# A change to a kernel

A Trainium2 kernel in raw Bass. Each change is traced through the code before it is run; then its result is given, and at the end why.

## The inputs

The reference program's inputs, by name, type and shape:

~~~text
L0_attn_x: float32 [2, 2048, 256]
L0_attn_Wq: float32 [256, 256]
L0_attn_Wk: float32 [256, 256]
L0_attn_Wv: float32 [256, 256]
L0_attn_Wg: float32 [256, 256]
L0_attn_Wo: float32 [256, 256]
L0_attn_Wb: float32 [256, 16]
L0_attn_Wa: float32 [256, 16]
L0_attn_dt_bias: float32 [16]
L0_attn_A_log: float32 [16]
L0_attn_norm_w: float32 [16]
L0_ffn_w_gate: int32 [768, 256]
L0_ffn_w_up: int32 [768, 256]
L0_ffn_w_down: int32 [256, 768]
L1_attn_Lambda_real: float32 [128]
L1_attn_Lambda_imag: float32 [128]
L1_attn_C_real: float32 [256, 128]
L1_attn_C_imag: float32 [256, 128]
L1_attn_param_D: float32 [256]
L1_attn_gamma: float32 [256]
L1_attn_beta: float32 [256]
L1_ffn_weights: float32 [256, 256]
L1_ffn_scale: float32 [256]
L1_ffn_bias: float32 [256]
~~~

## The kernel

This version passes the check below. Parts that the changes do not touch are left out, as marked.

~~~python
from contextlib import ExitStack
import concourse.bass as bass
from concourse import mybir
F32 = mybir.dt.float32
F32R = mybir.dt.float32r
I32 = mybir.dt.int32
ALU = mybir.AluOpType
ACT = mybir.ActivationFunctionType
AX_X = mybir.AxisListType.X
P = 128
DM = 256
KD = DM // P
# ... lines 13 to 17 left out
NT = 32
TB = 16
NBLK = NT // BLK
# ... lines 21 to 38 left out
def bcast_mid(ap, n):
    return ap.unsqueeze(1).to_broadcast([ap.shape[0], n, ap.shape[1]])
# ... lines 41 to 46 left out
def build(nc, io):
    ctx = ExitStack()
    with ctx:
# ... lines 50 to 53 left out
        B = Box()
        B.io = io
        B.nc = nc
        B.psum = ctx.enter_context(nc.psum_tensor("psum", [P, 4096], F32))[:]
        B.bank = [B.psum[:, 512 * i:512 * i + 512] for i in range(8)]
        B.X_sb = sb("X", NT * DM)
        B.X = B.X_sb[:].rearrange("p (t d) -> p t d", t=NT)
        B.stats = sb("ln_stats", 6 * BLK)
        B.mean_var = sb("ln_mean_var", 2 * NT)
        B.MV = B.mean_var[:].rearrange("p (t two) -> p t two", two=2)
        B.rstd, B.shift = sb("ln_rstd", NT), sb("ln_shift", NT)
        B.minus_half = sb("minus_half", NT)
        B.consts = sb("consts", N_CONST)
        c = B.consts
        B.ident, B.upto, B.after, B.head_diag, B.flip = (c[:, i * P:(i + 1) * P] for i in range(5))
        B.seen, B.unseen = c[:, 5 * P:5 * P + 32], c[:, 5 * P + 32:5 * P + 64]
        B.parity, B.block_rows = c[:, 5 * P + 64:5 * P + 66], c[:, 5 * P + 66:5 * P + 70]
        B.pair_diag, B.row_group = c[:, 5 * P + 70:5 * P + 102], c[:, 5 * P + 102:6 * P + 102]
        B.qk_eps, B.o_eps = c[:, 6 * P + 102:6 * P + 103], c[:, 6 * P + 103:6 * P + 104]
        B.ident_sb, B.group_sb = sb("ident_r", P), sb("row_group_r", P)
        B.ident_r, B.group_r = (x[:].bitcast(F32R) for x in (B.ident_sb, B.group_sb))
        B.w_gate = sb("w_gate", KD * HID)
        B.w_up = sb("w_up", KD * HID)
        B.w_down = sb("w_down", MH * DM)
        B.w_bin = sb("w_bin", KD * DM)
        B.pow_re = sb("pow_re", P + 1)
        B.pow_im = sb("pow_im", P + 1)
        B.neg_pow_im = sb("neg_pow_im", P + 1)
        B.into_re = sb("into_re", P)
        B.into_im = sb("into_im", P)
        B.C_re = sb("C_re", DM)
        B.C_im = sb("C_im", DM)
        B.step_im_neg = sb("step_im_neg", 1)
        B.step_diag, B.step_diag_neg = sb("step_diag", P), sb("step_diag_neg", P)
        B.taps_dram = nc.dram_tensor("taps_scratch", (DM, 2 * P), F32, kind="Internal")
        B.P_dram = nc.dram_tensor("within_scratch", (NT, 65536), F32, kind="Internal")
        B.T_dram = nc.dram_tensor("inverse_scratch", (NT, 65536), F32, kind="Internal")
        B.xT_dram = nc.dram_tensor("turned_scratch", (KD, P * NT * P), F32, kind="Internal")
        B.g_dram = nc.dram_tensor("decay_scratch", (2, NT * NH * P), F32, kind="Internal")
        B.eg_dram = nc.dram_tensor("faded_scratch", (NT, NH * P), F32, kind="Internal")
        B.Kd_dram = nc.dram_tensor("key_scratch", (NT, P * DM), F32, kind="Internal")
        S = Box()
        S.phase = sem("phase_end")
        S.dve, S.pool, S.act = sem("dve_own"), sem("pool_own"), sem("act_own")
# ... lines 98 to 127 left out
        B.X2, B.MV2, B.rows = made["late"].X2, made["late"].MV2, made["late"].rows
        B.rstd2, B.shift2, B.U, B.N2 = made["late"].rstd2, made["late"].shift2, made["late"].U, made["late"].N2
# ... lines 130 to 133 left out
        B.gates_xn, B.ffn_xn, B.binary_xn = made["gates"].xn, made["ffn"].xn, made["binary"].xn
# ... lines 135 to 177 left out
    S.consts_in = sem("consts_in")
    S.x_in = [sem(f"x_in{b}") for b in range(NBLK)]
    S.raw_in = [sem(f"raw_in{i}") for i in range(4)]
    S.out = sem("out_done")
def first_memory(M, take):
    ffn_memory(M, take)
    M.raw = [take("raw_gate", KD * HID), take("raw_up", KD * HID), take("raw_down", MH * DM), take("raw_bin", KD * DM)]
def start_sync(e, B, M, S, run):
    io = B.io
    e.dma_start(B.consts[:], io["consts"]).then_inc(S.consts_in, 16)
    for b in range(NBLK):
        for q in range(4):
            rows = bass.AP(tensor=io["x"].tensor, offset=((q % 2) * 2048 + (q // 2) * 32 + BLK * b * 64) * DM, ap=[[DM, 32], [64 * DM, BLK], [1, DM]])
            e.dma_start(B.X[32 * q:32 * q + 32, BLK * b:BLK * b + BLK, :], rows).then_inc(S.x_in[b], 16)
# ... lines 192 to 221 left out
def first_stats(v, own, B, S, run, b, j):
    if run == 0 and j == 0:
        v.wait_ge(S.x_in[b], 64)
    i = tile_stats(v, own, B, B.X, B.MV, BLK * b + j)
# ... lines 226 to 231 left out
def row_factors(g, own, B, MV, t0, t1):
    rstd, shift = B.rstd[:, t0:t1], B.shift[:, t0:t1]
    g.tensor_scalar(shift, MV[:, t0:t1, 0], -1.0, None, ALU.mult)
    own.seq(g.tensor_scalar(rstd, MV[:, t0:t1, 1], 1e-5, None, ALU.add))
    own.seq(g.tensor_tensor(rstd, rstd, B.minus_half[:, t0:t1], ALU.pow))
    return g.tensor_tensor(shift, shift, rstd, ALU.mult)
def tile_stats(v, own, B, X, MV, t):
    s = B.stats[:, 6 * (t % BLK):6 * (t % BLK) + 6]
    own.seq(v.bn_stats(s, X[:, t, :]))
    return v.bn_aggr(MV[:, t, :], s)
def normalize(v, B, dst, X, MV, t):
    return v.tensor_scalar(dst, X[:, t, :], MV[:, t, 0:1], B.rstd[:, t:t + 1], ALU.subtract, ALU.mult)
def ffn_sems(S, sem):
    S.xn, S.xt_ps, S.xt_hi, S.xt_lo = sem("f_xn"), sem("f_xt_ps"), sem("f_xt_hi"), sem("f_xt_lo")
    S.gate_mm, S.up_mm, S.silu = sem("f_gate_mm"), sem("f_up_mm"), sem("f_silu")
    S.hid, S.hid_hi, S.hid_lo = sem("f_hid"), sem("f_hid_hi"), sem("f_hid_lo")
    S.out_mm, S.x_new = sem("f_out_mm"), sem("f_x_new")
    S.f_stats, S.f_rstd, S.f_done, S.w_ready = sem("f_stats"), sem("f_rstd"), sem("f_done"), sem("f_w_ready")
    S.f_new = sem("f_new")
def ffn_memory(M, take):
    M.xn = take("xn", BLK * DM)
    M.XT = [[[take(f"XT{s}{hl}{k}", 512) for k in range(KD)] for hl in range(2)] for s in range(2)]
    M.H = [[take(f"H{s}{hl}", MH * 512) for hl in range(2)] for s in range(2)]
    M.silu = [take(f"silu{i}", 512) for i in range(3)]
    M.hid = [take(f"hid{i}", 512) for i in range(3)]
# ... lines 257 to 318 left out
def ffn_scalar(a, own, B, M, S, run):
    blocks = 0 if run == 0 else NBLK
    base = MH * blocks
    def rows(b):
# ... lines 323 to 327 left out
        block_rows(a, B, B.X, M.xn, b).then_inc(S.xn, 1)
# ... lines 329 to 341 left out
    for b in range(2):
        a.wait_ge(S.f_new, blocks + b + 1)
        if run == 0:
# ... lines 345 to 347 left out
            block_rows(a, B, B.X, B.gates_xn[b], b).then_inc(S.a_xn, 1)
        else:
            block_rows(a, B, B.X, B.binary_xn[b], b).then_inc(S.b_xn, 1)
def ffn_vector(v, own, B, M, S, run):
# ... lines 352 to 358 left out
    def gate_up(b, m):
        n = MH * b + m
        v.wait_ge(S.silu, base + n + 1)
        v.wait_ge(S.up_mm, base + n + 1)
        if n >= 3:
            v.wait_ge(S.hid_lo, base + n - 2)
        v.tensor_tensor(M.hid[n % 3], M.silu[n % 3], B.bank[2 + n % 2][:], ALU.mult).then_inc(S.hid, 1)
        v.wait_ge(S.hid, base + n + 1)
        if b >= 2 and m == 0:
            v.wait_ge(S.out_mm, tiles + BLK * (b - 1))
        v.tensor_copy(M.H[b % 2][0][:, m * 512:(m + 1) * 512].bitcast(F32R), M.hid[n % 3]).then_inc(S.hid_hi, 1)
        if m >= 2 and b + AHEAD < NBLK:
            first_stats(v, own, B, S, run, b + AHEAD, m - 2)
        if run == 0 and n == MH * (NBLK - 2):
            v.wait_ge(S.raw_in[3], 16)
            own.seq(v.tensor_scalar(M.raw[3], M.raw[3], 0.0, 2.0, ALU.is_ge, ALU.mult))
            v.tensor_scalar(B.w_bin[:], M.raw[3], -1.0, None, ALU.add)
    def down(b):
        for j in range(BLK):
            t = BLK * b + j
            v.wait_ge(S.out_mm, tiles + t + 1)
            v.scalar_tensor_tensor(out=B.X[:, t, :], in0=B.bank[6 + t % 2][:, 0:DM], scalar=0.5 / (127.0 * 127.0),
                                   in1=B.X[:, t, :], op0=ALU.mult, op1=ALU.add).then_inc(S.x_new, 1)
            v.wait_ge(S.x_new, tiles + t + 1)
            i = tile_stats(v, own, B, B.X, B.MV, t)
        i.then_inc(S.f_done, 1)
    ffn_order(gate_up, nothing, turn, down)
def ffn_gpsimd(g, own, B, M, S, run):
    blocks = 0 if run == 0 else NBLK
    base = MH * blocks
    def new_factors(b):
        g.wait_ge(S.f_done, blocks + b + 1)
        row_factors(g, own, B, B.MV, BLK * b, BLK * b + BLK).then_inc(S.f_new, 1)
    def gate_up(b, m):
        n = MH * b + m
        hi, lo = (M.H[b % 2][hl][:, m * 512:(m + 1) * 512] for hl in range(2))
        g.wait_ge(S.hid_hi, base + n + 1)
        g.tensor_tensor(lo.bitcast(F32R), M.hid[n % 3], hi, ALU.subtract).then_inc(S.hid_lo, 1)
        if m == 1 and b + 2 < NBLK:
            first_factors(g, own, B, S, run, b + 2)
        if m == MH - 1 and b > 0:
            new_factors(b - 1)
    ffn_order(gate_up, nothing, nothing, nothing)
    new_factors(NBLK - 1)
def scaled_rows(a, B, X, dst, t):
    return a.activation(dst, X[:, t, :], ACT.Identity, bias=B.shift[:, t:t + 1], scale=B.rstd[:, t:t + 1])
def block_rows(a, B, X, dst, b):
    for j in range(BLK):
        i = scaled_rows(a, B, X, dst[:, j * DM:(j + 1) * DM], BLK * b + j)
    return i
STATS_LAG, ROOT_LAG, ROWS_LAG, FLIP_LAG = 2, 3, 4, 5
FLIPPED = 2 * (NBLK - FLIP_LAG)
def two(ap):
    return ap.rearrange("p (q d) -> p q d", q=2)
def both_of(ap, k):
    return ap[:, k:NT:TB, :]
def moved_stats(v, own, B, S, b):
    v.wait_ge(S.late_in[b], 64 + 128)
    for t in (2 * b, 2 * b + 1, TB + 2 * b, TB + 2 * b + 1):
        i = tile_stats(v, own, B, B.X2, B.MV2, t)
    i.then_inc(S.m_stats, 1)
def moved_factors(g, own, B, S, b):
    mean, var = (B.MV2[:, :, i].rearrange("p (q t) -> p q t", q=2)[:, :, 2 * b:2 * b + 2] for i in range(2))
    rstd, shift, half = (x.rearrange("p (q t) -> p q t", q=2)[:, :, 2 * b:2 * b + 2] for x in (B.rstd2, B.shift2, B.minus_half[:]))
    g.wait_ge(S.m_stats, b + 1)
    g.tensor_scalar(shift, mean, -1.0, None, ALU.mult)
    own.seq(g.tensor_scalar(rstd, var, 1e-5, None, ALU.add))
    own.seq(g.tensor_tensor(rstd, rstd, half, ALU.pow))
    g.tensor_tensor(shift, shift, rstd, ALU.mult).then_inc(S.m_rstd, 1)
def input_rows(a, B, S, k):
    a.wait_ge(S.m_rstd, k // 2 + 1)
    if k >= 2:
        a.wait_ge(S.n_flip, k - 1)
    for q in range(2):
        t = q * TB + k
        i = a.activation(B.N2[k % 2][:, q * DM:(q + 1) * DM], B.X2[:, t, :], ACT.Identity, bias=B.shift2[:, t:t + 1], scale=B.rstd2[:, t:t + 1])
    i.then_inc(S.n_xn, 1)
def input_flip(pe, B, S, k):
    pe.wait_ge(S.n_xn, k + 1)
    if k >= 2:
        pe.wait_ge(S.n_gamma, k - 1)
    pe.matmul(B.bank[6 + k % 2][:], B.flip, B.N2[k % 2], start=True, stop=True).then_inc(S.n_flip, 1)
# ... lines 441 to 450 stand in the diff
    S.b_clip, S.b_x, S.b_weights, S.rows_in = sem("b_clip"), sem("b_x"), sem("b_weights"), sem("rows_in")
    S.late_in = S.x_in
def late_memory(M, take):
    M.X2 = take("X", NT * DM).rearrange("p (t d) -> p t d", t=NT)
    M.MV2 = take("mean_var", 2 * NT).rearrange("p (t two) -> p t two", two=2)
    M.rstd2, M.shift2 = take("rstd", NT), take("shift", NT)
    M.U = take("U", NT * DM).rearrange("p (t d) -> p t d", t=NT)
    M.N2 = [take(f"N2{i}", 2 * DM) for i in range(2)]
    M.rows = [take(f"{n}_row", DM) for n in ("scale", "bias", "gamma", "beta")]
def binary_memory(M, take):
    M.Y = [take(f"Y{i}", 2 * DM) for i in range(4)]
    M.xn = [take(f"xn{i}", BLK * DM) for i in range(2)]
    M.XT = [[take(f"XT{s}{k}", 512) for k in range(KD)] for s in range(3)]
def binary_tensor(pe, B, M, S, run):
    blocks, pairs = run * NBLK, run * NT // 2
    def turn(b):
        pe.wait_ge(S.b_xn, blocks + b + 1)
        for k in range(KD):
            if blocks + b > 0:
                pe.wait_ge(S.b_xt, 2 * (blocks + b - 1) + k + 1)
            for j in range(BLK):
                i = pe.transpose(B.bank[4 + k][:, j * P:(j + 1) * P], M.xn[b % 2][:, j * DM + k * P:j * DM + (k + 1) * P], B.ident)
            i.then_inc(S.b_xt_ps, 1)
    def project(b):
        pe.wait_ge(S.b_xt, 2 * (blocks + b) + 2)
        pe.wait_ge(S.b_weights, 1)
        for h in range(2):
            p = 2 * b + h
            if p >= 4:
                pe.wait_ge(S.b_clip, pairs + p - 3)
            o = B.bank[p % 4]
            for j in range(2):
                for k in range(KD):
                    i = pe.matmul(o[:, j * DM:(j + 1) * DM], M.XT[b % 3][k][:, (2 * h + j) * P:(2 * h + j + 1) * P],
                                  B.w_bin[:, k * DM:(k + 1) * DM], start=(k == 0), stop=(k == KD - 1))
            i.then_inc(S.b_mm, 1)
    turn(0)
    turn(1)
    for b in range(NBLK):
        if run == 0 and b >= FLIP_LAG:
            input_flip(pe, B, S, 2 * (b - FLIP_LAG))
            input_flip(pe, B, S, 2 * (b - FLIP_LAG) + 1)
        project(b)
        if b + 2 < NBLK:
            turn(b + 2)
def binary_scalar(a, own, B, M, S, run):
    blocks, pairs = run * NBLK, run * NT // 2
    X = B.X if run == 0 else B.X2
    def norm(b):
        if run == 1:
            a.wait_ge(S.b_rstd, b + 1)
        block_rows(a, B, X, M.xn[b % 2], b).then_inc(S.b_xn, 1)
    def keep(b):
        for k in range(KD):
            a.wait_ge(S.b_xt_ps, 2 * (blocks + b) + k + 1)
            if b >= 3:
                a.wait_ge(S.b_mm, pairs + 2 * (b - 2))
            a.activation(M.XT[b % 3][k], B.bank[4 + k][:], ACT.Copy).then_inc(S.b_xt, 1)
    if run == 1:
        norm(0)
        norm(1)
    for b in range(NBLK):
        keep(b)
        if b + 2 < NBLK:
            norm(b + 2)
        if run == 0 and b >= ROWS_LAG:
            input_rows(a, B, S, 2 * (b - ROWS_LAG))
            input_rows(a, B, S, 2 * (b - ROWS_LAG) + 1)
def binary_vector(v, own, B, M, S, run):
    pairs = run * NT // 2
    def stats(b):
        for t in range(BLK * b, BLK * b + BLK):
            i = tile_stats(v, own, B, B.X2, B.MV2, t)
        i.then_inc(S.b_stats, 1)
    def weights():
        scale_row, bias_row = B.rows[0], B.rows[1]
        v.wait_ge(S.rows_in, 64)
        for k in range(KD):
            w = B.w_bin[:, k * DM:(k + 1) * DM]
            i = v.scalar_tensor_tensor(out=w, in0=w, scalar=0.5, in1=scale_row, op0=ALU.mult, op1=ALU.mult)
        i.then_inc(S.b_weights, 1)
        own.seq(v.tensor_scalar(bias_row, bias_row, 0.5, None, ALU.mult))
    def clip(b):
        for p in (2 * b, 2 * b + 1):
            v.wait_ge(S.b_mm, pairs + p + 1)
            if p >= 4:
                v.wait_ge(S.b_x, pairs + p - 3)
            y = M.Y[p % 4]
# ... lines 539 to 544 stand in the diff
        for b in range(3):
            stats(b)
    for b in range(NBLK):
        if run == 1 and b + 3 < NBLK:
            stats(b + 3)
# ... lines 550 to 556 stand in the diff
    X = B.X if run == 0 else B.X2
    pairs = run * NT // 2
    def factors(b):
        g.wait_ge(S.b_stats, b + 1)
        row_factors(g, own, B, B.MV2, BLK * b, BLK * b + BLK).then_inc(S.b_rstd, 1)
    if run == 1:
        for b in range(3):
            factors(b)
    for b in range(NBLK):
        if run == 1 and b + 3 < NBLK:
# ... lines 567 to 579 stand in the diff
        for r, name in zip(B.rows, ("scale", "bias", "gamma", "beta")):
            e.dma_start(r, all_rows(B.io[name], DM)).then_inc(S.rows_in, 16)
        for b in range(NBLK):
            e.wait_ge(S.b_x, pairs + 2 * (b + 1))
            for q in range(4):
                for odd in range(2):
                    t, to = (q % 2) * TB + 2 * b, 64 * odd + 32 * (q // 2)
                    src = B.X[32 * q:32 * q + 32, BLK * b + odd:BLK * b + BLK:2, :]
                    e.dma_start(B.X2[to:to + 32, t:t + 2, :], src).then_inc(S.late_in[b], 16)
        return
    out = B.io["out"].rearrange("(t p) d -> p t d", p=P)
    for b in range(NBLK):
        e.wait_ge(S.b_x, pairs + 2 * (b + 1))
        e.dma_start(out[:, BLK * b:BLK * b + BLK, :], B.X2[:, BLK * b:BLK * b + BLK, :]).then_inc(S.out, 16)
def taps_sems(S, sem):
    S.lam_in = sem("lam_in")
    S.lam_curves, S.lam_parts, S.lam_mm = sem("lam_curves"), sem("lam_parts"), sem("lam_mm")
    S.taps_ready, S.taps_out = sem("taps_ready"), sem("taps_out")
def taps_memory(M, take):
    M.lam, M.Craw, M.work = take("lam", 2), take("Craw", 2 * DM), take("work", 24)
    M.tmp, M.ctmp = take("tmp", 2 * P), take("ctmp", 2 * DM)
def taps_load(e, B, M, S):
    io = B.io
    e.dma_start(M.lam[:, 0:1], io["lam_re"].rearrange("(n a) -> n a", a=1)).then_inc(S.lam_in, 16)
    e.dma_start(M.lam[:, 1:2], io["lam_im"].rearrange("(n a) -> n a", a=1)).then_inc(S.lam_in, 16)
    e.dma_start(M.Craw[:, 0:DM], io["C_re"]).then_inc(S.lam_in, 16)
    e.dma_start(M.Craw[:, DM:], io["C_im"]).then_inc(S.lam_in, 16)
    e.dma_start(M.work[:, 16:18], io["param_D"]).then_inc(S.lam_in, 16)
def taps_store(e, B, M, S):
    e.wait_ge(S.taps_ready, KD)
    e.dma_start(B.taps_dram.ap().rearrange("(k p) n -> p k n", p=P), M.taps).then_inc(S.taps_out, 16)
def taps_exponents(a, own, M, S):
    a.wait_ge(S.lam_in, 80)
    own.seq(a.activation(M.work[:, 0:2], M.lam, ACT.Exp))
    a.activation(M.work[:, 2:3], M.work[:, 0:1], ACT.Exp, scale=-1.0).then_inc(S.lam_curves, 1)
def taps_sines(a, M, S):
    a.wait_ge(S.lam_parts, 1)
    a.activation(M.work[:, 5:6], M.work[:, 4:5], ACT.Sin)
    a.activation(M.work[:, 6:7], M.work[:, 4:5], ACT.Sin, scale=0.5).then_inc(S.lam_curves, 1)
def taps_keep_powers(a, B, S):
    a.wait_ge(S.lam_mm, 1)
    a.activation(B.into_re[:], B.bank[6][:, 0:P], ACT.Copy)
    a.activation(B.into_im[:], B.bank[6][:, P:2 * P], ACT.Copy)
def taps_turn_powers(pe, B, S):
    pe.wait_ge(S.lam_parts, 2)
    pe.transpose(B.bank[6][:, 0:P], B.pow_re[:, 0:P], B.ident)
    pe.transpose(B.bank[6][:, P:2 * P], B.pow_im[:, 0:P], B.ident).then_inc(S.lam_mm, 1)
def taps_products(pe, B, S):
    pe.wait_ge(S.lam_parts, 3)
    for k in range(KD):
        o = B.bank[7][:, k * P:(k + 1) * P]
        pe.matmul(o, B.C_re[:, k * P:(k + 1) * P], B.pow_re[:, 0:P], start=True, stop=False)
        i = pe.matmul(o, B.C_im[:, k * P:(k + 1) * P], B.neg_pow_im[:, 0:P], start=False, stop=True)
    i.then_inc(S.lam_mm, 1)
def taps_angle(v, own, B, M, S):
    seq = own.seq
    def col(k):
        return M.work[:, k:k + 1]
    v.wait_ge(S.lam_curves, 1)
    seq(v.tensor_scalar(col(3), col(1), 1.0 / (TWO_PI_A + TWO_PI_B), ROUND, ALU.mult, ALU.add))
    seq(v.tensor_scalar(col(3), col(3), -ROUND, None, ALU.add))
    seq(v.scalar_tensor_tensor(out=col(4), in0=col(3), scalar=-TWO_PI_A, in1=col(1), op0=ALU.mult, op1=ALU.add))
    seq(v.scalar_tensor_tensor(out=col(4), in0=col(3), scalar=-TWO_PI_B, in1=col(4), op0=ALU.mult, op1=ALU.add))
    v.tensor_scalar(col(4), col(4), 3.1415925, -3.1415925, ALU.min, ALU.max).then_inc(S.lam_parts, 1)
    v.memset(B.pow_re[:, 0:1], 1.0)
    v.memset(B.pow_im[:, 0:1], 0.0)
    v.memset(M.taps, 0.0)
def taps_double(v, own, B, M, first, end):
    seq, w = own.seq, first
    while w < end:
        R, I = B.pow_re[:, 1:1 + w], B.pow_im[:, 1:1 + w]
        br, bi = B.pow_re[:, w:w + 1], B.pow_im[:, w:w + 1]
        v.tensor_scalar(M.tmp[:, 0:w], I, bi, None, ALU.mult)
        seq(v.tensor_scalar(M.tmp[:, P:P + w], I, br, None, ALU.mult))
        v.scalar_tensor_tensor(out=B.pow_re[:, 1 + w:1 + 2 * w], in0=R, scalar=br, in1=M.tmp[:, 0:w], op0=ALU.mult, op1=ALU.subtract)
        seq(v.scalar_tensor_tensor(out=B.pow_im[:, 1 + w:1 + 2 * w], in0=R, scalar=bi, in1=M.tmp[:, P:P + w], op0=ALU.mult, op1=ALU.add))
        w *= 2
def taps_first_powers(v, own, B, M, S):
    seq = own.seq
    def col(k):
# ... lines 660 to 662 left out
    seq(v.tensor_scalar(col(7), col(7), -2.0, 1.0, ALU.mult, ALU.add))
# ... lines 664 to 672 left out
def taps_weights(v, own, B, M, S):
# ... lines 674 to 676 left out
    seq(v.tensor_scalar(col(8), B.pow_re[:, 1:2], -1.0, None, ALU.add))
    v.tensor_tensor(col(9), col(0), col(0), ALU.mult)
    seq(v.tensor_tensor(col(10), col(1), col(1), ALU.mult))
    seq(v.tensor_tensor(col(9), col(9), col(10), ALU.add))
# ... lines 681 to 687 left out
    seq(v.tensor_tensor(col(14), col(11), col(12), ALU.add))
# ... lines 689 to 693 left out
    v.scalar_tensor_tensor(out=B.C_im[:], in0=M.Craw[:, 0:DM], scalar=col(14), in1=M.ctmp[:, DM:], op0=ALU.mult, op1=ALU.add).then_inc(S.lam_parts, 1)
def taps_keep(v, own, B, M, S):
    v.wait_ge(S.lam_in, 80)
    for k in range(KD):
        v.wait_ge(S.lam_mm, 2)
        own.seq(v.tensor_copy(M.taps[:, k, P:2 * P], B.bank[7][:, k * P:(k + 1) * P]))
        v.tensor_tensor(M.taps[:, k, P:P + 1], M.taps[:, k, P:P + 1], M.work[:, 16 + k:17 + k], ALU.add).then_inc(S.taps_ready, 1)
# ... lines 701 to 703 left out
    S.w_in, S.vec_in = sem("d_w_in"), sem("d_vec_in")
    S.a_xn, S.a_xn2, S.a_xt_ps, S.a_xt = sem("a_xn"), sem("a_xn2"), sem("a_xt_ps"), sem("a_xt")
    S.a_logit, S.a_rows, S.a_turned = sem("a_logit"), sem("a_rows"), sem("a_turned")
    S.a_neg, S.a_exp1, S.a_plus = sem("a_neg"), sem("a_exp1"), sem("a_plus")
    S.a_g, S.a_parts, S.a_faded = sem("a_g"), sem("a_parts"), sem("a_faded")
    S.a_g_ps, S.a_nb_ps, S.a_g_rows = sem("a_g_ps"), sem("a_nb_ps"), sem("a_g_rows")
    S.xt_out, S.g_out = [sem("xt_out0"), sem("xt_out1")], sem("g_out")
    S.a_ln, S.a_decay, S.a_cum, S.a_sum = sem("a_ln"), sem("a_decay"), sem("a_cum"), sem("a_sum")
    S.a_sums, S.a_last = sem("a_sums"), sem("a_last")
def shared_memory(M, take):
    M.w_in = take("w_in", KD * (QKVG + 2 * NH)).rearrange("p (k n) -> p k n", k=KD)
    M.w_out = take("w_out", KD * DM)
    M.nb = [take(f"nb{i}", NG) for i in range(2)]
    M.eg, M.bekd = take("eg", NG), take("bekd", NG)
    M.egl = take("egl", NT * 8)
    M.G = [take(f"G{i}", NH * SUB) for i in range(2)]
def gates_memory(M, take):
    M.xn = [take(f"xn{i}", BLK * DM) for i in range(2)]
    M.g_hiT, M.g_loT, M.egT = (take(n, NG) for n in ("g_hiT", "g_loT", "egT"))
    M.taps = take("taps", KD * 2 * P).rearrange("p (k n) -> p k n", k=KD)
    M.vec = take("vec", 2 * NH + 1)
    M.dt_row, M.A_row, M.nw_col = M.vec[:, 0:NH], M.vec[:, NH:2 * NH], M.vec[:, 2 * NH:]
    M.hexp = take("hexp", G2 * P)
    M.sums = take("sums", P)
# ... lines 728 to 816 left out
def gates_scalar(a, own, B, M, S, run):
    bank = B.bank
    def norm(b):
        a.wait_ge(S.a_xt_ps, 2 * (b - 1))
        for j in range(2):
            i = scaled_rows(a, B, B.X, M.xn[b % 2][:, j * DM:(j + 1) * DM], BLK * b + j)
# ... lines 823 to 869 left out
def gates_vector(v, own, B, M, S, run):
    bank, seq = B.bank, own.seq
    def norm(b):
        v.wait_ge(S.a_xt_ps, 2 * (b - 1))
        for j in range(2, BLK):
            i = normalize(v, B, M.xn[b % 2][:, j * DM:(j + 1) * DM], B.X, B.MV, BLK * b + j)
# ... lines 876 to 888 left out
    for hf in range(2):
# ... lines 890 to 893 left out
        v.tensor_tensor(half(w1[:, 0:NG]), src[:, :, :, NH:], M.dt_row.unsqueeze(1).unsqueeze(1).to_broadcast([P, 4, 4, NH]), ALU.add)
# ... lines 895 to 898 left out
    v.tensor_scalar(w2, w2, 1.0, None, ALU.add).then_inc(S.a_plus, 1)
    v.wait_ge(S.a_ln, 1)
    seq(v.scalar_tensor_tensor(out=w2[:, 0:NG], in0=w1[:, 0:NG], scalar=0.0, in1=w2[:, 0:NG], op0=ALU.max, op1=ALU.add))
    seq(v.tensor_scalar(w2[:, 0:NG], w2[:, 0:NG], -1.0, None, ALU.mult))
    v.tensor_tensor(M.adec.rearrange("p (t n) -> p t n", n=NH), w2[:, 0:NG].rearrange("p (t n) -> p t n", n=NH),
                    bcast_mid(M.A_row, NT), ALU.mult).then_inc(S.a_decay, 1)
# ... lines 905 to 913 left out
    v.tensor_tensor(w1[:, 0:NG], bank[1][:], M.lnb, ALU.add).then_inc(S.a_faded, 1)
# ... lines 915 to 919 left out
def gates_gpsimd(g, own, B, M, S, run):
    for G in M.G:
        for rows, src in ((slice(0, SUB), B.seen), (slice(SUB, 2 * SUB), B.unseen)):
            spread = bcast_mid(src[rows, :], NH)
# ... lines 924 to 1054 left out
def delta_tensor(pe, B, M, S, run):
# ... lines 1056 to 1126 left out
    def from_state(t, half):
# ... lines 1128 to 1135 left out
        X = M.S0[t % 2] if half == 0 else M.X1
        for s in range(2):
            q = 2 * half + s
            for g in range(G2):
                for r in range(4):
                    rows = slice(SUB * r, SUB * r + SUB)
                    i = pe.matmul(bank[6][rows, (2 * q + g) * SUB:(2 * q + g + 1) * SUB], M.WT[rows, g * P + SUB * q:g * P + SUB * q + SUB],
                                  X[rows, (2 * s + g) * SUB:(2 * s + g + 1) * SUB], start=False, stop=(s == 1 and g == 1), skip_group_check=True)
# ... lines 1144 to 1157 left out
    def outputs(t):
# ... lines 1159 to 1172 left out
        for g in range(G2):
            for q in range(4):
                X = M.wide[q // 2]
                i = pe.matmul(bank[5][SUB * q:SUB * q + SUB, g * P:(g + 1) * P], M.QgT[t % 7][:, g * P + SUB * q:g * P + SUB * q + SUB],
                              X[:, (2 * (q % 2) + g) * P:(2 * (q % 2) + g + 1) * P], start=False, stop=(g == G2 - 1), skip_group_check=True)
# ... lines 1178 to 1210 left out
def delta_scalar(a, own, B, M, S, run):
# ... lines 1212 to 1290 left out
    def widen(t, half):
# ... lines 1292 to 1299 left out
        X = M.S1 if half else M.S0[t % 2]
        for c in range(4):
            rows = slice(SUB * c, SUB * c + SUB)
            i = a.activation(states(M.wide[half])[rows, :, SUB * c:SUB * c + SUB], states(X)[rows, :, :], ACT.Copy)
# ... lines 1304 to 1346 left out
    block_rows(a, B, B.X, B.ffn_xn, 0).then_inc(S.xn, 1)
def delta_vector(v, own, B, M, S, run):
    bank, seq = B.bank, own.seq
    kk = (bank[2], bank[0])
    def sum_qk(t):
# ... lines 1352 to 1354 left out
        v.tensor_reduce(M.ssq, M.sq.rearrange("p (n d) -> p n d", d=HD), AX_X, ALU.add).then_inc(S.p_sum, 1)
# ... lines 1356 to 1390 left out
    def solve(n, first, end):
        for turn in range(first, end):
# ... lines 1393 to 1407 left out
            if j <= 2:
                c = 1 if second else 0
                v.wait_ge(S.i_step, solve_count(m, j - 1))
                i = v.scalar_tensor_tensor(out=R3[:, c, j + 1:], in0=R3[:, j, j + 1:], scalar=R3[:, c, j:j + 1], in1=R3[:, c, j + 1:],
                                           op0=ALU.mult, op1=ALU.add)
            elif n_after <= 2:
                c = SUB - 1 if second else j + 1
                v.wait_ge(S.i_step, solve_count(m, 2 * j - 3))
                i = v.scalar_tensor_tensor(out=R3[:, 0:j, c], in0=R3[:, 0:j, j], scalar=R3[:, j, c:c + 1], in1=R3[:, 0:j, c],
                                           op0=ALU.mult, op1=ALU.add)
            else:
                t3 = M.tmp[:, 0:j * n_after].rearrange("p (c i) -> p c i", c=j)
                v.wait_ge(S.i_step, solve_count(m, k))
                if second:
                    i = v.tensor_tensor(after, after, t3, ALU.add)
# ... lines 1423 to 1426 left out
    def own_heads(t, half):
# ... lines 1428 to 1430 left out
        v.tensor_tensor(states(M.Bm), states(bank[6][:, DM:DM + P]), bcast_mid(B.pair_diag, 4), ALU.mult).then_inc(S.s_bm, 1)
    def new_state(t, half):
# ... lines 1433 to 1438 left out
        else:
# ... lines 1440 to 1442 left out
            v.tensor_tensor(M.S0[(t + 1) % 2], M.E1, M.Bm, ALU.add).then_inc(S.s_x, 1)
    def sum_o(t):
# ... lines 1445 to 1447 left out
        v.tensor_reduce(M.o_ss, heads(M.o_sq), AX_X, ALU.add).then_inc(S.o_sum, 1)
# ... lines 1449 to 1452 left out
    def add_o(t):
        v.wait_ge(S.o_w, t + 1)
        v.tensor_tensor(B.X[:, t, :], bank[7][:, DM:], B.X[:, t, :], ALU.add).then_inc(S.o_x, 1)
    def new_stats(t):
        v.wait_ge(S.o_x, t + 1)
        tile_stats(v, own, B, B.X, B.MV, t)
# ... lines 1459 to 1486 left out
def delta_gpsimd(g, own, B, M, S, run):
# ... lines 1488 to 1518 left out
    def middle_state(t):
# ... lines 1520 to 1523 left out
        g.tensor_tensor(M.S1, M.E0, M.Bm, ALU.add).then_inc(S.s_1, 1)
# ... lines 1525 to 1553 left out
def space_sems(S, sem):
    S.n_xn, S.n_flip, S.n_gamma, S.n_u = sem("n_xn"), sem("n_flip"), sem("n_gamma"), sem("n_u")
# ... lines 1556 to 1564 left out
def inputs_in(k):
    return range(min(FLIPPED + 3 * k, TB), min(FLIPPED + 3 * k + 3, TB))
# ... lines 1567 to 1576 left out
def space_tensor(pe, B, M, S, run):
    bank = B.bank
    def product(i):
        if i == 0:
            pe.wait_ge(S.n_u, TB)
# ... lines 1582 to 1605 left out
    def into(k):
        pe.wait_ge(S.n_u, k + 1)
# ... lines 1608 to 1615 left out
            m.then_inc(S.st_mm, 1)
        taps(k - 1, 1)
    def turned(k):
        prev = M.S[(k + 1) % 2]
        pe.wait_ge(S.st_new, k)
        pe.matmul(bank[2 * (k % 2)][:], B.step_diag_neg[:], prev[1], start=False, stop=True)
        pe.matmul(bank[2 * (k % 2) + 1][:], B.step_diag[:], prev[0], start=False, stop=True).then_inc(S.st_mm, 1)
    def out(k):
        if k >= 2:
            pe.wait_ge(S.st_x, k - 1)
        pe.wait_ge(S.z_re, k)
        pe.matmul(bank[4][:], B.pow_re[:, 1:P + 1], M.Z[k % 2][0], start=True, stop=False)
        taps(k, 2)
        pe.wait_ge(S.z_im, k)
        pe.matmul(bank[4][:], B.neg_pow_im[:, 1:P + 1], M.Z[k % 2][1], start=False, stop=True).then_inc(S.st_y, 1)
        taps(k, 3)
    into(0)
    for k in range(TB):
        if 1 <= k < TB - 1:
            turned(k)
        for j in inputs_in(k):
            input_flip(pe, B, S, j)
        if k + 1 < TB - 1:
            into(k + 1)
        else:
            taps(k, 0)
            taps(k, 1)
        if k >= 1:
            out(k)
def space_scalar(a, own, B, M, S, run):
    for k in range(2 * (NBLK - ROWS_LAG), TB):
        input_rows(a, B, S, k)
    for i in range(NLOAD):
        a.wait_ge(S.h_mm, i + 1)
        if i >= 2:
            a.wait_ge(S.h_turn, i - 1)
        a.activation(M.rows[i % 2], B.bank[6][:], ACT.Copy).then_inc(S.h_rows, 1)
def space_vector(v, own, B, M, S, run):
    bank = B.bank
    lam_re, lam_im = B.pow_re[:, P:P + 1], B.pow_im[:, P:P + 1]
    C_re, C_im = bcast_mid(B.C_re[:], 2), bcast_mid(B.C_im[:], 2)
    def new_states(k):
        cur, prev = M.S[k % 2], M.S[(k + 1) % 2]
        v.wait_ge(S.st_mm, k + 1)
        re, im = bank[2 * (k % 2)][:], bank[2 * (k % 2) + 1][:]
        if k == 0:
            v.tensor_copy(cur[0], re)
            v.tensor_copy(cur[1], im).then_inc(S.st_new, 1)
            return
        v.scalar_tensor_tensor(out=cur[0], in0=prev[0], scalar=lam_re, in1=re, op0=ALU.mult, op1=ALU.add)
        v.scalar_tensor_tensor(out=cur[1], in0=prev[1], scalar=lam_re, in1=im, op0=ALU.mult, op1=ALU.add).then_inc(S.st_new, 1)
    def products(k):
        (re, im), z = M.S[(k + 1) % 2], M.Z[k % 2]
        v.wait_ge(S.st_new, k)
        if k >= 3:
            v.wait_ge(S.st_y, k - 2)
        v.tensor_tensor(two(z[0]), C_re, two(re), ALU.mult)
        v.tensor_tensor(two(M.W[0]), C_im, two(im), ALU.mult).then_inc(S.z_w, 1)
        v.tensor_tensor(two(z[1]), C_re, two(im), ALU.mult)
        v.wait_ge(S.z_w, 2 * k - 1)
        v.tensor_tensor(z[0], z[0], M.W[0], ALU.subtract).then_inc(S.z_re, 1)
        v.tensor_tensor(two(M.W[1]), C_im, two(re), ALU.mult).then_inc(S.z_w, 1)
        v.wait_ge(S.z_w, 2 * k)
        v.tensor_tensor(z[1], z[1], M.W[1], ALU.add).then_inc(S.z_im, 1)
    def add_within(i):
        xv = B.X2[:, :, i * CPG:(i + 1) * CPG]
        v.wait_ge(S.h_turn, i + 1)
        v.wait_ge(S.n_u, TB)
        v.tensor_tensor(xv, bank[5 + 2 * (i % 2)][:].rearrange("p (c t) -> p t c", t=NT), xv, ALU.add).then_inc(S.h_x, 1)
        v.wait_ge(S.h_x, i + 1)
    def add_between(k):
        x = both_of(B.X2, k)
        v.wait_ge(S.st_y, k)
        v.tensor_tensor(x, two(bank[4][:]), x, ALU.add).then_inc(S.st_x, 1)
        v.wait_ge(S.st_x, k)
    for k in range(TB):
        if k < TB - 1:
            new_states(k)
        if k >= 1:
            for i in loads_ended(k - 1):
# ... lines 1696 to 1701 stand in the diff
            moved_stats(v, own, B, S, NBLK - STATS_LAG + k)
        if k >= 1:
            add_between(k)
    for i in loads_ended(TB - 1):
        add_within(i)
def space_gpsimd(g, own, B, M, S, run):
# ... lines 1708 to 1715 stand in the diff
    same = (i[:, None] // SUB) == (i[None, :] // SUB)
    parts = [np.eye(P), (i[:, None] <= i[None, :]) & same, (i[:, None] > i[None, :]) & same,
             (i[:, None] // HD) == (i[None, :] // HD), np.eye(P)[::-1], (i % SUB)[:, None] <= j, -(2.0 ** 40) * ((i % SUB)[:, None] > j),
             (i // HD % 2)[:, None] == np.arange(2), (i // SUB)[:, None] == np.arange(4),
             (i // HD % 2)[:, None] == (j // HD)[None, :], (((i % 4)[:, None] == (i // SUB)[None, :]) & (i < 8)[:, None]) | (((i % SUB)[:, None] == (i % SUB)[None, :]) & (i // SUB == 1)[:, None]),
             np.full((P, 1), 1e-6), np.full((P, 1), HD * 1e-5)]
    return np.concatenate([np.asarray(p, np.float32) for p in parts], axis=1)
def head_rows():
    import numpy as np
    h, c = np.arange(P)[:, None], np.arange(G2 * P)[None, :]
    return (h == c // HD).astype(np.float32)
_RENAMED = {"w_gate": "L0_ffn_w_gate", "w_up": "L0_ffn_w_up", "w_down": "L0_ffn_w_down", "w_bin": "L1_ffn_weights",
            "scale": "L1_ffn_scale", "bias": "L1_ffn_bias", "gamma": "L1_attn_gamma", "beta": "L1_attn_beta",
            "lam_re": "L1_attn_Lambda_real", "lam_im": "L1_attn_Lambda_imag", "C_re": "L1_attn_C_real",
            "C_im": "L1_attn_C_imag", "param_D": "L1_attn_param_D", "Wq": "L0_attn_Wq", "Wk": "L0_attn_Wk",
            "Wv": "L0_attn_Wv", "Wg": "L0_attn_Wg", "Wo": "L0_attn_Wo", "Wb": "L0_attn_Wb", "Wa": "L0_attn_Wa",
            "dt_bias": "L0_attn_dt_bias", "A_log": "L0_attn_A_log", "norm_w": "L0_attn_norm_w"}
_TRANSPOSED = ("w_gate", "w_up", "w_down", "w_bin", "C_re", "C_im")
def kernel(_launch=None, **inputs):
    import numpy as np
    import concourse.bacc as bacc
    from concourse.bass_utils import run_bass_kernel_spmd as run
    nc = bacc.Bacc("TRN2", target_bir_lowering=False, num_devices=1)
    x = np.asarray(inputs["L0_attn_x"])
    B, L, D = x.shape
    arrays = {"x": np.ascontiguousarray(x.reshape(B * L, D)), "consts": constants(), "hexp": head_rows()}
    for name, full in _RENAMED.items():
        a = np.asarray(inputs[full])
        if name == "param_D":
            a = a.reshape(KD, P).T
        if name == "norm_w":
            a = np.tile(a, P // HD).reshape(P, 1)
        arrays[name] = np.ascontiguousarray(a.T if name in _TRANSPOSED else a)
    io = {n: nc.dram_tensor(f"in_{n}", a.shape, mybir.dt.from_np(a.dtype), kind="ExternalInput").ap()
          for n, a in arrays.items()}
    io["out"] = nc.dram_tensor("out", (B * L, D), F32, kind="ExternalOutput").ap()
    build(nc, io)
    ins = {f"in_{n}": a for n, a in arrays.items()}
    if _launch:
        return _launch(nc, ins)
    r = run(nc, [ins], core_ids=[0])
    return r.results[0]["out"].reshape(B, L, D)
~~~

## The check

Each version is built for the chip and then run in the instruction-level simulator with its race detector on. The run must end, and the outputs must be finite and agree with the reference within bounds. A version can fail by a data race, a semaphore race, a deadlock, NaN or inf, wrong values, a read of memory that it has not written, or a refusal by the build. The simulator fills memory that was never written with NaN and refuses most reads of bytes that still belong to an earlier tile.

## Change 1, to the kernel above

~~~diff
--- before.py
+++ after.py
@@ -441,10 +441,10 @@
 def input_strength(v, B, S, k):
     v.wait_ge(S.n_flip, k + 1)
     v.tensor_tensor(both_of(B.U, k), two(B.bank[6 + k % 2][:]), bcast_mid(B.rows[2], 2), ALU.mult).then_inc(S.n_gamma, 1)
-def input_offset(g, B, S, k):
+def input_offset(v, B, S, k):
     u = both_of(B.U, k)
-    g.wait_ge(S.n_gamma, k + 1)
-    g.tensor_tensor(u, u, bcast_mid(B.rows[3], 2), ALU.add).then_inc(S.n_u, 1)
+    v.wait_ge(S.n_gamma, k + 1)
+    v.tensor_tensor(u, u, bcast_mid(B.rows[3], 2), ALU.add).then_inc(S.n_u, 1)
 def binary_sems(S, sem):
     S.b_stats, S.b_rstd, S.m_stats, S.m_rstd = sem("b_stats"), sem("b_rstd"), sem("m_stats"), sem("m_rstd")
     S.b_xn, S.b_xt_ps, S.b_xt, S.b_mm = sem("b_xn"), sem("b_xt_ps"), sem("b_xt"), sem("b_mm")
@@ -539,6 +539,12 @@
             both = B.bank[p % 4].rearrange("p (j n) -> p j n", j=2)
             own.seq(v.tensor_tensor(y.rearrange("p (j n) -> p j n", j=2), both, bcast_mid(B.rows[1], 2), ALU.add))
             v.tensor_scalar(y, y, -50.0, 50.0, ALU.max, ALU.min).then_inc(S.b_clip, 1)
+    def add_x(b):
+        X = B.X if run == 0 else B.X2
+        for p in (2 * b, 2 * b + 1):
+            v.wait_ge(S.b_clip, pairs + p + 1)
+            x = X[:, 2 * p:2 * p + 2, :]
+            v.tensor_tensor(x, M.Y[p % 4].rearrange("p (j n) -> p j n", j=2), x, ALU.add).then_inc(S.b_x, 1)
     if run == 0:
         weights()
     else:
@@ -550,7 +556,11 @@
         if run == 0 and b >= FLIP_LAG:
             input_strength(v, B, S, 2 * (b - FLIP_LAG))
             input_strength(v, B, S, 2 * (b - FLIP_LAG) + 1)
+            input_offset(v, B, S, 2 * (b - FLIP_LAG))
+            input_offset(v, B, S, 2 * (b - FLIP_LAG) + 1)
         clip(b)
+        if run == 0 or b == NBLK - 1:
+            add_x(b)
         if run == 0 and b >= STATS_LAG:
             moved_stats(v, own, B, S, b - STATS_LAG)
 def binary_gpsimd(g, own, B, M, S, run):
@@ -567,13 +577,10 @@
             factors(b + 3)
         if run == 0 and b >= ROOT_LAG:
             moved_factors(g, own, B, S, b - ROOT_LAG)
-        for p in (2 * b, 2 * b + 1):
+        for p in (2 * b, 2 * b + 1) if run == 1 and b < NBLK - 1 else ():
             g.wait_ge(S.b_clip, pairs + p + 1)
             x = X[:, 2 * p:2 * p + 2, :]
             g.tensor_tensor(x, M.Y[p % 4].rearrange("p (j n) -> p j n", j=2), x, ALU.add).then_inc(S.b_x, 1)
-        if run == 0 and b >= FLIP_LAG:
-            input_offset(g, B, S, 2 * (b - FLIP_LAG))
-            input_offset(g, B, S, 2 * (b - FLIP_LAG) + 1)
 def binary_sync(e, B, M, S, run):
     pairs = run * NT // 2
     if run == 0:
@@ -1696,6 +1703,8 @@
                 add_within(i)
         for j in inputs_in(k):
             input_strength(v, B, S, j)
+        for j in inputs_in(k):
+            input_offset(v, B, S, j)
         if k < TB - 1:
             products(k + 1)
         if NBLK - STATS_LAG + k < NBLK:
@@ -1708,8 +1717,6 @@
     for k in range(TB):
         if NBLK - ROOT_LAG + k < NBLK:
             moved_factors(g, own, B, S, NBLK - ROOT_LAG + k)
-        for j in inputs_in(k):
-            input_offset(g, B, S, j)
 def constants():
     import numpy as np
     i, j = np.arange(P), np.arange(SUB)
~~~

### Trace

1. The hunks, in the diff's order.
   - `input_offset` takes `v` for `g`. It touches U, rows[3], `n_gamma` and `n_u`.
   - `add_x` is new on the Vector queue. It reads Y[p%4], updates X or X2 in place, waits `b_clip` and increments `b_x`.
   - The Vector loop of the binary stage gains two `input_offset` calls for b>=FLIP_LAG, and `add_x(b)` when `run == 0 or b == NBLK - 1`.
   - The GpSimd loop keeps its add only for run 1 with b<NBLK-1, and loses its offsets.
   - `space_vector` gains the offsets after the strengths; `space_gpsimd` loses them.

2. Constants. BLK is not printed, but `take(f"XT{s}{hl}{k}", 512)` beside `j * P` over `range(BLK)` gives BLK=4. So NBLK=8, a block has two pairs, a run has 16, and FLIPPED = 2*(8-5) = 6.

3. Does the moved `input_offset` have its data? `rows[3]` arrives under `rows_in`, and `weights()` on the Vector queue has `v.wait_ge(S.rows_in, 64)` before the loop in run 0. The U it reads comes from `input_strength`, which increments `n_gamma`; the offset waits `n_gamma >= k+1`. The Trainium skill says the Vector pipeline drain does not by itself make a same-engine read-after-write safe, and this semaphore wait supplies the order. Both inputs are SBUF operands over the same 128 partitions, legal for this engine.

4. Can offsets on the Vector queue deadlock the binary stage? At b=5: strength(0) and strength(1) wait `n_flip` 1 and 2. The flips need `n_xn`, from `input_rows` at ACT b=4, which needs `m_rstd` 1, from `moved_factors(0)` at GpSimd b=3, which needs `m_stats` 1, from Vector b=2. That needs `late_in[0]` = 64+128, from DMAs behind `b_x >= 2`, which `add_x(0)` raised at Vector b=0. No arrow returns to b=5. The offsets then wait only for the two strengths just before them. At b=7, k=4 and 5, the chain is the same shifted by two blocks: `m_rstd` 3 needs `moved_stats(2)` at Vector b=4. It ends.

5. The space stage. `inputs_in` gives 6,7,8 at k=0; 9,10,11 at k=1; 12,13,14 at k=2; 15 at k=3; empty later. With 6 from the binary stage, `n_u` reaches 16, all from one queue. Strength(8) now precedes offset(6), so does flip 8 need `n_u` 7? It waits `n_xn` 9 and `n_gamma` 7, neither from offsets. PE's `into(1)`, ahead of later flips, needs `n_u` 2, given in the binary stage. `into(7)`, at k=6, needs 8, given at Vector k=0.

6. `add_within` waits `n_u >= TB` on the same queue that now raises `n_u`. `loads_ended` is left out. However, `n_u` 16 already required strength(15), issued on this queue at k=3 after that trip's `add_within`; a call at k<=3 would therefore already have hung the passing code. Offset(15) follows strength(15) immediately, so a call at k>=4 meets it issued. The question closes.

7. `add_x` in run 0. For p=0, `v.wait_ge(S.b_clip, 1)` orders the read of Y[0]. In clip(2), p=4 waits `b_x >= 1`, already issued in `add_x(0)`. At p=15, the wait is `b_x >= 12`, raised by `add_x(5)`. ACT's reads of B.X block b precede the write through `b_xn`, `b_xt_ps`, `b_xt`, `b_mm`, `b_clip`. Run 0 is sound: the single queue takes `b_x` from 0 to 16.

8. Between runs, `b_x` changes its incrementing engine from Vector to GpSimd. The first GpSimd add in run 1 waits `b_clip >= 17`. Vector reaches that clip only after `moved_stats(7)`, whose `late_in[7]` DMAs wait `b_x >= 16`. All sixteen old increments are therefore finished.

9. Run 1, trips 0 to 6. GpSimd adds p=0..13 and takes `b_x` from 17 through 30. Sync waits 18, 20, ... 30, 32, with `e.wait_ge(S.b_x, pairs + 2 * (b + 1))`. At b=3, the wait is 24. Is any Vector increment possible by then? Vector's first is after clip(7), which waits `b_x >= 27` at p=14. So the first four waits, and the one for 26, are met by GpSimd alone.

10. Run 1, b=7. Clip(7) waits `b_x >= 16+14-3 = 27`, then `16+15-3 = 28`. The latter proves GpSimd's p=0..11 done, and nothing of p=12 and 13. `add_x(7)` then waits `b_clip >= 31` and 32, its own queue's increments, and increments `b_x` for p=14 and 15. Does any other printed wait hold Vector until p=13's add? `b_mm` at 31 and 32 comes from PE, whose project waits `b_clip >= 16+p-3`, that is Vector clips, and `b_xt`; neither involves GpSimd's p=12 or 13. `stats` and `b_rstd` concern `b+3`, and the factors for block 7 are issued at GpSimd b=4, before p=12. No order exists.

11. The consequence at 30. Sync's wait for block 6, `b_x >= 16+14 = 30`, can be met by p=0..13 from GpSimd, or by p=0..12 (29) plus Vector's p=14. It can even be met by p=0..11 (28) plus p=14 and 15. In the latter cases the output DMA reads `B.X2[:, 24:28, :]` while GpSimd still updates tiles 26 and 27, and in the last case tiles 24 and 25 too. The Trainium skill states that the engines run in parallel with semaphores as their only synchronisation, so Vector's short tail work may pass GpSimd's. Previously GpSimd's one queue raised all counts in order.

12. Other places. `for p in (2 * b, 2 * b + 1) if ... else ():` parses as a conditional iterable. X2 tiles 28..31 are written by Vector alone. The final wait of 32 needs all sixteen increments and is unambiguous.

13. Weighing. Run 0, the offsets and the space stage hold. The one fault is `b_x` in run 1: two engines increment it without order while a wait for 30 lies between. It is a structural ambiguity whichever engine wins in time, and the unordered DMA read of X2 follows from that same wait. The forecast is a semaphore race, with the data race on block 6 as its companion.

Verdict before the run: it fails with a semaphore race (chance of passing: 8 in 100).

### Result

The version failed with a semaphore race.

~~~text
SemaphoreRace: DVE (I-19365) increments semaphore 144:b_x from 30 to 31 and is not ordered after SP (I-21687)'s wait for it >= 30, which can be met by Pool (I-20489) (incremented it to 29), Pool (I-20491) (incremented it to 30) and also by Pool (I-20489) (incremented it to 29) and this update: on hardware the wait may pass after either.
~~~

## Trying a fix

Steps 10 and 11 found it: DVE I-19365 is `add_x(7)` at p=14, 30 to 31; Pool I-20489 and I-20491 are p=12 and 13, reaching 29 and 30; SP I-21687 is block 6's wait. Vector must first wait for Pool's 30.

~~~diff
--- before.py
+++ after.py
@@ -541,4 +541,6 @@
             v.tensor_scalar(y, y, -50.0, 50.0, ALU.max, ALU.min).then_inc(S.b_clip, 1)
     def add_x(b):
+        if run == 1:
+            v.wait_ge(S.b_x, pairs + 2 * b)
         X = B.X if run == 0 else B.X2
         for p in (2 * b, 2 * b + 1):
~~~

In run 1, `pairs + 2 * b` is 16+14 = 30, reached by Pool's p=13 alone, so Vector's 31 and 32 follow every increment that Sync's wait counted. Pool's last adds need only `b_clip` 29 and 30 from clip(6), already issued, so no cycle forms. Run 0 is unchanged with one incrementing queue. The remaining risk is a second fault in left-out lines, which touches the moved offsets. Chance of passing: 92 in 100.

The patched version passed the check.

The pass confirms that one added wait for 30 before `add_x(7)` closes the race, and that no second fault hid behind it in this check; the patched version was not run on a chip. It cures the fault in the ordering and keeps the whole change. It gives up one overlap: Vector's last two adds no longer run beside Pool's p=12 and 13. The wait for Pool's 30 is not the only cure: ordering Vector's increments after Sync's wait for 30 would satisfy the rule as well.

## Why change 1 failed

An increment that a wait did not count is safe when it is ordered after that wait, or after the increments that the wait counted; Vector's was ordered after neither. This is settled from the tools' source. Before the change, one GpSimd queue issued every increment of `b_x` in order.

A chip could be harmed: engines synchronise only through semaphores, per the Trainium skill, so the output DMA could read tiles 26 and 27 of X2 before p=13 updates them (not run).

The trace in hindsight. The forecast was right. Steps 10 and 11 decided it and hold: the clip's wait for 28 leaves p=12 and 13 open. The alternative of 28 plus p=14 and 15 also follows from the code, but the message does not name it. Steps 5, 6 and 8 lean on left-out lines, for BLK, `loads_ended` or the order of the stages. The patched version keeps the moved offsets and run 0's `add_x` and passes, so those doubts close for the check. The companion that step 13 forecast, the early DMA read of block 6, has no opening in the patched version, where Vector waits for 30 first.

To carry over. When part of a counter's increments moves to a second engine, recount each intermediate wait on it: check that each increment the wait is not meant to count, on either engine, is ordered after that wait, or after every increment the wait is meant to count.
